# A change to a kernel

A Trainium2 kernel in Tile. Each change is traced through the code before it is run; then its result is given, and at the end why.

## The inputs

From the reference program:

~~~python
kernel_name = 'mk_seq_preln_d1_jaxref_r4_85541d'
_drawn_inputs = setup_inputs
def setup_inputs(seed: int=0):
    np.random.seed(seed)
    _w = jnp.asarray
    def _L0_attn_setup():
        import jax, jax.numpy as jnp
        import numpy as np
        B, T, D, H = (64, 128, 256, 256)
        key = jax.random.key(seed)
        k1, k2, k3 = jax.random.split(key, 3)
        scale = 0.02
        return {'x': jax.random.normal(k1, (B, T, D), dtype=jnp.float32), 'Wi': jax.random.normal(k2, (H, D), dtype=jnp.float32) * scale, 'bi': jnp.zeros((H,), dtype=jnp.float32), 'Wh': jax.random.normal(k3, (H, H), dtype=jnp.float32) * scale, 'bh': jnp.zeros((H,), dtype=jnp.float32)}
    _L0_attn_in = _L0_attn_setup()
    def _L0_ffn_setup():
        import jax, jax.numpy as jnp
        import numpy as np
        B, T, D = (4, 512, 256)
        H, DH, E, SEL = (8, 64, 5, 2)
        def _topk_mask(logits, k):
            _, idx = jax.lax.top_k(logits, k)
            return jnp.sum(jax.nn.one_hot(idx, logits.shape[-1], dtype=logits.dtype), axis=-2)
        key = jax.random.key(seed)
        ks = jax.random.split(key, 7)
        s = 0.02
        x = jax.random.normal(ks[0], (B, T, D), dtype=jnp.float32)
        Wq = jax.random.normal(ks[1], (D, H * DH), dtype=jnp.float32) * s
        Wk = jax.random.normal(ks[2], (D, H * DH), dtype=jnp.float32) * s
        Ws = jax.random.normal(ks[3], (D, H * E), dtype=jnp.float32) * s
        Wd = jax.random.normal(ks[4], (D, H * E), dtype=jnp.float32) * s
        Wv = jax.random.normal(ks[5], (E, D, DH), dtype=jnp.float32) * s
        Wo = jax.random.normal(ks[6], (E, DH, D), dtype=jnp.float32) * s
        return {'x': x, 'Wq': Wq, 'Wk': Wk, 'Ws': Ws, 'Wd': Wd, 'Wv': Wv, 'Wo': Wo}
    _L0_ffn_in = _L0_ffn_setup()
    _d = {'L0_attn_x': _L0_attn_in['x'], 'L0_attn_Wi': _L0_attn_in['Wi'], 'L0_attn_bi': _L0_attn_in['bi'], 'L0_attn_Wh': _L0_attn_in['Wh'], 'L0_attn_bh': _L0_attn_in['bh'], 'L0_ffn_Wq': _L0_ffn_in['Wq'], 'L0_ffn_Wk': _L0_ffn_in['Wk'], 'L0_ffn_Ws': _L0_ffn_in['Ws'], 'L0_ffn_Wd': _L0_ffn_in['Wd'], 'L0_ffn_Wv': _L0_ffn_in['Wv'], 'L0_ffn_Wo': _L0_ffn_in['Wo']}
    _x0 = _d['L0_attn_x']
    _d['L0_attn_x'] = jax.random.normal(jax.random.fold_in(jax.random.key(seed), 1), (2, 2048, 256), dtype=_x0.dtype)
    del _x0
    return _d
def setup_inputs(seed=0):
    import zlib
    import numpy as np
    out = dict(_drawn_inputs(seed))
    spreads = {'L0_attn_bi': (0.0, 0.1), 'L0_attn_bh': (0.0, 0.1)}
    factors = {'L0_ffn_Wq': 8.0,
     'L0_ffn_Wk': 8.0,
     'L0_ffn_Ws': 7.448,
     'L0_ffn_Wd': 5.795,
     'L0_ffn_Wv': 2.752,
     'L0_ffn_Wo': 2.773}
    for name, (base, spread) in spreads.items():
        noise = np.random.default_rng([zlib.crc32(name.encode()), seed]).standard_normal(out[name].shape)
        drawn = base * np.exp(spread * noise) if base else spread * noise
        out[name] = jnp.asarray(drawn.astype(out[name].dtype))
    for name, factor in factors.items():
        out[name] = (out[name] * factor).astype(out[name].dtype)
    return out
~~~

## The kernel

This version passes the check below. Parts that the changes do not touch are left out, as marked.

~~~python
from contextlib import ExitStack
import concourse.bass as bass
import concourse.tile as tile
from concourse import mybir
from concourse.masks import make_identity
from concourse._compat import with_exitstack
F32 = mybir.dt.float32
I32 = mybir.dt.int32
AF = mybir.ActivationFunctionType
ALU = mybir.AluOpType
AX = mybir.AxisListType
P = 128
EPS = 1e-5
PSUM = bass.MemoryType.PSUM
@with_exitstack
def rnn_then_switchhead_kernel(
# ... lines 17 to 28 left out
    Wo: bass.AP,
    out: bass.AP,
):
    nc = tc.nc
    B, T, D = x.shape
    E, _, DH = Wv.shape
    H = Wq.shape[1] // DH
    KC = D // P
    NCH = T // P
    NP = H // 2
    QB = 512
    NQ = T // QB
    QS = QB // P
    ED = E * DH
    HE = H * E
    SCALE = float(DH) ** -0.5
    const = ctx.enter_context(tc.tile_pool(name="const", bufs=1))
    keep = ctx.enter_context(tc.tile_pool(name="keep", bufs=1))
    rw = ctx.enter_context(ExitStack())
    rconst = rw.enter_context(tc.tile_pool(name="rconst", bufs=1))
    xt = []
    for c in range(NCH):
        t = rconst.tile([P, B, D], F32, tag=f"x{c}", name=f"x{c}")
# ... lines 52 to 58 stand in the diff
            out=xt[c], in_=x.rearrange("b (n s) d -> s n b d", s=NCH)[c]
        )
    load_x(0)
    wi = rconst.tile([P, KC, D], F32, name="wi")
    wh = rconst.tile([P, KC, D], F32, name="wh")
    bias = rconst.tile([P, 2, KC], F32, name="bias")
    bsum = rconst.tile([P, KC], F32, name="bsum")
    nc.scalar.dma_start(out=wi, in_=WiT.rearrange("(c p) h -> p c h", p=P))
    nc.scalar.dma_start(out=wh, in_=WhT.rearrange("(c p) h -> p c h", p=P))
    with nc.allow_non_contiguous_dma(reason="two columns of biases"):
        nc.scalar.dma_start(out=bias[:, 0, :], in_=bi.rearrange("(c p) -> p c", p=P))
        nc.scalar.dma_start(out=bias[:, 1, :], in_=bh.rearrange("(c p) -> p c", p=P))
    ident = const.tile([P, P], F32, name="ident")
# ... lines 72 to 94 stand in the diff
    nc.vector.memset(unit, 1.0)
    den_low = const.tile([P, B * H * NQ], F32, name="den_low")
    xT_of = [keep.tile([P, KC, T], F32, name=f"xT{b}") for b in range(B)]
    gates_of = [keep.tile([P, NCH, 2 * HE], F32, name=f"gates{b}") for b in range(B)]
    gl_of = {}
    def new_logits(b, k):
        gl_of[b, k] = keep.tile([P, NCH // 2, 2 * HE], F32, tag=f"gl{k}", name=f"gl{b}_{k}")
    def stats(dst, src):
        nc.vector.bn_stats(dst[0], src)
        nc.vector.bn_aggr(dst[1], dst[0])
    def roots(pool, var, n, nm):
        got = {}
        def begin():
            v = pool.tile([P, n], F32, tag="rt_v", name=f"v{nm}")
            nc.vector.tensor_scalar(v, var, EPS, None, ALU.add)
            half = pool.tile([P, n], I32, tag="rt_i", name=f"i{nm}")
            nc.vector.tensor_scalar(half, v.bitcast(I32), 1, None, ALU.logical_shift_right)
            y = pool.tile([P, n], I32, tag="rt_y", name=f"y{nm}")
            nc.vector.tensor_scalar(y, half, -1.0, float(0x5F3759DF), ALU.mult, ALU.add)
            got["v"], got["y"] = v, y.bitcast(F32)
        def better(k):
            v, y = got["v"], got["y"]
            a = pool.tile([P, n], F32, tag="rt_a", name=f"a{nm}_{k}")
# ... lines 118 to 135 left out
    HN = NCH // 2
# ... lines 137 to 139 left out
    def choose(pool, scratch, b, c0, nm):
        G = 8 * 2 * H
        got = {}
        def pair(d):
            if d == 1:
                got[0] = pool.tile([P, G, E], F32, tag="rank", bufs=1, name=f"rank{nm}")
            rank = got[0]
            if d == 1:
                nc.scalar.copy(rank, base.unsqueeze(1).to_broadcast([P, G, E]))
            g = gl_of[b, c0 // HN].rearrange("p c (g e) -> p (c g) e", e=E)
            w = E - d
            above = scratch([P, G, w], f"ge{nm}_{d}")
            nc.vector.tensor_tensor(above, g[:, :, 0:w], g[:, :, d:], ALU.is_ge)
            nc.vector.tensor_tensor(rank[:, :, d:], rank[:, :, d:], above, ALU.add)
            nc.vector.tensor_tensor(rank[:, :, 0:w], rank[:, :, 0:w], above, ALU.subtract)
        def settle():
            sg = scratch([P, 8, HE], f"sg{nm}")
            nc.scalar.activation(sg, gl_of[b, c0 // HN][:, :, 0:HE], AF.Sigmoid)
            gt = gates_of[b][:, c0 : c0 + 8, :]
            nc.vector.tensor_scalar(
                gt.rearrange("p c (g e) -> p (c g) e", e=E), got[0], 1.5, None, ALU.is_lt
            )
            nc.vector.tensor_tensor(gt[:, :, 0:HE], gt[:, :, 0:HE], sg, ALU.mult)
        return [lambda d=d: pair(d) for d in range(1, E)] + [settle]
    TOL = 4 * 2.0**-23
    S0 = 2
    apart = const.tile([P, 1], F32, name="apart")
    IN = [(0, 2), (2, 2), (4, 4), (8, 4), (12, 4)]
    OUT = [(0, 8), (8, 4), (12, 4)]
    with tc.tile_pool(name="prep", bufs=2) as pp, tc.tile_pool(
        name="lna", bufs=2
    ) as lnp, tc.tile_pool(name="step", bufs=2) as sp, tc.tile_pool(
        name="ps_f", bufs=2, space=PSUM
    ) as ps_f, tc.tile_pool(name="ps_h", bufs=1, space=PSUM) as ps_h, tc.manual_schedule():
# ... lines 174 to 183 left out
                st = lnp.tile([P, 6], F32, tag="st", name=f"sta{c}_{b}")
# ... lines 185 to 191 left out
            nb = lnp.tile([P, n * B], F32, tag="nb", name=f"nba{g}")
# ... lines 193 to 197 left out
            xn = pp.tile([P, B, D], F32, tag="xn", bufs=3, name=f"xn{c}")
# ... lines 199 to 220 left out
            tp = ps_f.tile([P, KC, B, P], F32, tag="tp", name=f"tpa{c}")
# ... lines 222 to 286 left out
        mv2 = lnp.tile([P, NCH, 2], F32, tag="mv2", bufs=1, name="mv2")
        root_of = {}
        def residual(c):
            tp = ps_f.tile([P, B, KC, P], F32, tag="tp", name=f"tpb{c}")
# ... lines 291 to 297 left out
            st = lnp.tile([P, 6], F32, tag="st2", name=f"stb{c}")
            stats((st, mv2[:, c, :]), xt[c][:, 0, :])
            g = group_out[c]
            c0, n = OUT[g]
# ... lines 302 to 307 left out
            nb = lnp.tile([P, n], F32, tag="nb2", name=f"nbb{g}")
            offset(nb, m[:, :, 0], got["y"])
            root_of[g] = (got["y"], nb)
        def norm(c):
            g = group_out[c]
            r, nb = root_of[g]
            k = c - OUT[g][0]
            xn = pp.tile([P, D], F32, tag="xn2", bufs=4, name=f"xn2_{c}")
# ... lines 316 to 324 left out
        def turn(c):
            xn = made.pop(("n", c))
            tp = ps_f.tile([P, KC, P], F32, tag="px", name=f"tpc{c}")
# ... lines 328 to 330 left out
        def logits(c):
            if c % HN == 0:
                new_logits(0, c // HN)
            pg = ps_h.tile([P, 2 * HE], F32, tag="pg", name=f"pg{c}")
# ... lines 335 to 343 left out
        def compare():
# ... lines 345 to 347 left out
            good = sp.tile([P, KC, B, NS], F32, tag="good", bufs=1, name="good")
            nc.vector.tensor_scalar(good, off, TOL, None, ALU.is_le)
            nc.vector.scalar_tensor_tensor(good, off, -TOL, good, ALU.is_ge, ALU.mult)
            count = sp.tile([P, 1], F32, tag="count", bufs=1, name="count")
            nc.vector.tensor_reduce(
                count, good.rearrange("p c b n -> p (c b n)"), AX.X, ALU.add
            )
            nc.vector.tensor_scalar(apart, count, float(N) - 0.5, None, ALU.is_lt)
        jobs = {}
        for c in range(NCH):
            k = 9 + c // 2 if c < 8 else max(OUT[group_out[c]][0] + OUT[group_out[c]][1] + 1, 9 + c // 2)
            k += (c % 2) if c >= 12 else 0
            jobs.setdefault(k, []).append((norm, c))
            jobs.setdefault(k + 1, []).append((turn, c))
            jobs.setdefault(k + 2, []).append((logits, c))
        for k in range(max(jobs) + 1):
            if k < S:
                step_b(k)
            if 1 <= k <= S:
                residual(k - 1)
            for f, c in jobs.get(k, []):
# ... lines 369 to 399 stand in the diff
            for g in range(4):
                o, d0 = g // 2, h * DH + g % 2 * R
                nc.tensor.matmul(
                    pk[g * R : (g + 1) * R],
                    lhsT=wk[:, kc, d0 : d0 + R],
                    rhs=xc[:, kc, c0 // 2 : (c0 + HC) // 2, o, :],
                    start=kc == 0,
                    stop=kc == KC - 1,
                    tile_position=(0, g * R),
                )
# ... lines 410 to 416 stand in the diff
                nc.tensor.matmul(
                    pq[g * R : (g + 1) * R, :],
                    lhsT=wq[:, kc, d0 : d0 + R],
                    rhs=xT_of[b][:, kc, n * QB : (n + 1) * QB],
                    start=kc == 0,
                    stop=kc == KC - 1,
                    tile_position=(0, g * R),
                )
        q = ap.tile([P, QB], F32, tag="q", name=f"q{i}_{part}")
        qs = ap.tile([P, QB], F32, tag="qs", name=f"qs{i}_{part}")
        nc.scalar.mul(q, pq, -SCALE)
        nc.sync.dma_start(out=qs[0:DH, :], in_=q[DH:P, :])
# ... lines 429 to 465 stand in the diff
        pr = xq_of.pop(("p", i, part))
        nc.vector.tensor_reduce(v_of[i][:, 4 * part : 4 * part + 4, :], pr, AX.X, ALU.add)
# ... lines 468 to 474 stand in the diff
                nc.tensor.matmul(
                    ss[g * R : (g + 1) * R, o, :],
                    lhsT=k_of[i][half, c, g * R : (g + 1) * R],
                    rhs=q_of[i, n][o][half, :],
                    start=True,
                    stop=True,
                    tile_position=(o * DH, g * R),
                )
        return ss
    def stage(t, ss):
        u, c = t // HC, t % HC
        if c == 0:
            part_of[u] = ap.tile([P, HC], F32, tag="part", name=f"part{u}")
        p = ap.tile([P, 2, QB], F32, tag="p", bufs=RING, name=f"p{t}")
        nc.vector.tensor_scalar(
            p, ss, 1.0, None, ALU.mult, ALU.min, accum_out=part_of[u][:, c : c + 1]
        )
        ring[t] = p
        if c == HC - 1:
# ... lines 494 to 517 stand in the diff
        if c == 0:
            o_of[u] = ps_o.tile([P, QH], F32, tag="o", name=f"o{u}")
        for o in range(2):
            for g in range(2):
                nc.tensor.matmul(
                    o_of[u][g * DH : (g + 1) * DH, :],
                    lhsT=v_of[i][:, 2 * c + o, :],
                    rhs=ring[t][:, o, g * QH : (g + 1) * QH],
                    start=c == 0 and o == 0,
                    stop=c == HC - 1 and o == 1,
# ... lines 528 to 752 stand in the diff
    with tc.If(flag > 0):
        with tc.tile_pool(name="fr", bufs=1) as fr, tc.tile_pool(
            name="f2", bufs=2
        ) as f2, tc.tile_pool(name="ps_x", bufs=2, space=PSUM) as ps_x:
            def bank(shape, nm):
                return ps_x.tile(shape, F32, tag="x", name=nm)
            wia = fr.tile([P, KC, D], F32, name="wia")
            wha = fr.tile([P, KC, D], F32, name="wha")
            ba = fr.tile([P, 2, KC], F32, name="ba")
# ... lines 762 to 764 left out
            with nc.allow_non_contiguous_dma(reason="two columns of biases"):
                nc.sync.dma_start(out=ba[:, 0, :], in_=bi.rearrange("(c p) -> p c", p=P))
                nc.sync.dma_start(out=ba[:, 1, :], in_=bh.rearrange("(c p) -> p c", p=P))
            nc.vector.tensor_tensor(bs, ba[:, 0, :], ba[:, 1, :], ALU.add)
# ... lines 769 to 772 left out
            def rows_of(c, nm):
                xa = f2.tile([P, B, D], F32, tag="xa", name=f"xa{nm}{c}")
                nc.sync.dma_start(out=xa, in_=x.rearrange("b (n s) d -> s n b d", s=NCH)[c])
                return xa
            def normal(xa, nm):
                mv = f2.tile([P, B, 2], F32, tag="mva", name=f"mv{nm}")
                for b in range(B):
                    st = f2.tile([P, 6], F32, tag="sta", name=f"st{nm}_{b}")
# ... lines 781 to 784 left out
                xn = f2.tile([P, B, D], F32, tag="xna", name=f"xn{nm}")
# ... lines 786 to 795 left out
            for c in range(NCH):
                xn = normal(rows_of(c, "p"), f"fa{c}")
                tp = bank([P, KC, B, P], f"tpf{c}")
# ... lines 799 to 836 left out
            for k in range(2):
                for b in range(B):
                    new_logits(b, k)
                    for c in range(k * HN, (k + 1) * HN):
# ... lines 841 to 844 left out
                        tp = bank([P, KC, P], f"tpg{b}_{c}")
# ... lines 846 to 852 left out
                        st = f2.tile([P, 6], F32, tag="stb", name=f"stg{b}_{c}")
# ... lines 854 to 857 left out
                        xn = f2.tile([P, D], F32, tag="xnb", name=f"xng{b}_{c}")
                        nc.vector.tensor_scalar(
                            xn, xa, mv[:, 0, 0:1], got["y"], ALU.subtract, ALU.mult
                        )
                        tq = bank([P, KC, P], f"tph{b}_{c}")
                        for kc in range(KC):
                            nc.tensor.transpose(
                                tq[:, kc, :], xn[:, kc * P : (kc + 1) * P], ident
                            )
                        nc.vector.tensor_copy(xT_of[b][:, :, c * P : (c + 1) * P], tq)
                        pg = bank([P, 2 * HE], f"pgf{b}_{c}")
                        pv = bank([P, E, DH], f"pvf{b}_{c}")
                        for kc in range(KC):
                            nc.tensor.matmul(
                                pg,
                                lhsT=xT_of[b][:, kc, c * P : (c + 1) * P],
                                rhs=wsd[:, kc, :],
                                start=kc == 0,
                                stop=kc == KC - 1,
                            )
                        for kc in range(KC):
# ... lines 879 to 885 stand in the diff
                        nc.scalar.copy(gl_of[b, k][:, c % HN, :], pg)
                        xe = f2.tile([P, DH, E], F32, tag="xe", name=f"xe{b}_{c}")
                        nc.scalar.copy(xe, pv.rearrange("p e k -> p k e"))
                        nc.sync.dma_start(out=xvd[b, c // 4][:, c % 4], in_=xe)
                    for f in choose(f2, bank, b, k * HN, f"f{b}_{k}"):
                        f()
        with tc.tile_pool(name="rows", bufs=1) as rows, tc.tile_pool(
            name="row2", bufs=2
        ) as row2, tc.tile_pool(name="ps_a", bufs=1, space=PSUM) as ps_a, tc.tile_pool(
            name="ps_b", bufs=2, space=PSUM
        ) as ps_b:
            for b in range(B):
                nc.sync.dma_start(out=gd[:, :, b, :], in_=gates_of[b])
                ya = rows.tile([P, NCH, E, DH], F32, tag="ya", name=f"ya{b}")
                nc.vector.memset(ya, 0.0)
                with tc.For_i(0, H, 1) as h:
                    wqk = rows.tile([P, 2, KC, DH], F32, tag="wqk", name=f"wqk{b}")
                    gv = rows.tile([P, NCH, E], F32, tag="gv", name=f"gv{b}")
                    gm = rows.tile([P, NCH, E], F32, tag="gm", name=f"gm{b}")
                    for j, W in enumerate((Wq, Wk)):
# ... lines 906 to 925 left out
                    for j, f in enumerate((SCALE, 1.0)):
                        for n in range(NQ):
                            pj = ps_b.tile([DH, QB], F32, tag="pj", name=f"pj{b}_{j}_{n}")
# ... lines 929 to 937 left out
                    for c in range(NCH):
# ... lines 939 to 956 left out
                        for j in range(NCH):
                            pt = ps_b.tile([P, P], F32, tag="pj", name=f"pt{b}_{c}_{j}")
                            nc.tensor.transpose(pt, ea[:, j * P : (j + 1) * P], ident)
                            eT = row2.tile([P, P], F32, tag="eT", name=f"eT{b}_{c}_{j}")
                            nc.scalar.copy(eT, pt)
                            nc.tensor.matmul(
# ... lines 963 to 966 left out
                                stop=j == NCH - 1,
                            )
                        ra = row2.tile([P, 1], F32, tag="ra", name=f"ra{b}_{c}")
                        nc.vector.reciprocal(ra, da)
                        mra = row2.tile([P, E], F32, tag="mra", name=f"mra{b}_{c}")
                        nc.vector.tensor_scalar(mra, gm[:, c, :], ra, None, ALU.mult)
                        pra = row2.tile([P, E, DH], F32, tag="pra", name=f"pra{b}_{c}")
                        nc.vector.tensor_tensor(
                            pra,
                            oa.unsqueeze(1).to_broadcast([P, E, DH]),
                            mra.unsqueeze(2).to_broadcast([P, E, DH]),
                            ALU.mult,
# ... lines 979 to 1000 stand in the diff
def kernel(
    L0_attn_x,
    L0_attn_Wi,
    L0_attn_bi,
    L0_attn_Wh,
    L0_attn_bh,
    L0_ffn_Wq,
    L0_ffn_Wk,
# ... lines 1009 to 1012 left out
):
# ... lines 1014 to 1016 left out
    ins = {
        "x": L0_attn_x,
        "WiT": np.asarray(L0_attn_Wi).T,
        "bi": L0_attn_bi,
        "WhT": np.asarray(L0_attn_Wh).T,
# ... lines 1022 to 1042 left out
~~~

## The check

Each version is built for the chip and then run in the instruction-level simulator with its race detector on. The run must end, and the outputs must be finite and agree with the reference within bounds. A version can fail by a data race, a semaphore race, a deadlock, NaN or inf, wrong values, a read of memory that it has not written, or a refusal by the build. The simulator fills memory that was never written with NaN and refuses most reads of bytes that still belong to an earlier tile. Tile gives a tile its slot at its first write; tiles of one tag take their slots in the order in which the code first writes them, while other ready work may be reordered; a deadlock over slots is found when the kernel is built. The race detector takes semaphore waits and drains, with what follows from them, as order. Queue order serves between TensorE's matmuls and transposes, except in the row-tile case below; on another engine it does not order a compute instruction's write after an earlier compute instruction's read, whatever the distance. It also counts as data races, when nothing orders them, two engines on one PSUM bank and 32-partition quadrant, reads included; two matmuls from different row tiles of one tiling mode into one bank and quadrant; and two Pool instructions in which different Q7 cores both read or both write the same 16 partitions, the cores being counted from each operand's start partition. A wait on an engine's compute instruction covers its earlier compute instructions. Most reads of SBUF or PSUM bytes last written under another tensor's name are refused, padding included.

## Change 1, to the kernel above

~~~diff
--- before.py
+++ after.py
@@ -52,7 +52,7 @@
         xt.append(t)
     dram = ctx.enter_context(tc.tile_pool(name="dram", bufs=1, space=bass.MemoryType.DRAM))
     x1d = dram.tile([NCH, P, B, D], F32, name="x1d")
-    yd = dram.tile([B, T // 512, P, 4, E, DH], F32, name="yd")
+    yd = dram.tile([B, T // 512, P, 2, E, 2, DH], F32, name="yd")
     xvd = dram.tile([B, NCH // 4, P, 4, DH, E], F32, name="xvd")
     def load_x(c):
         nc.sync.dma_start(
@@ -72,23 +72,22 @@
     make_identity(nc, ident)
     for c in range(1, NCH):
         load_x(c)
-    wsd = const.tile([P, KC, 2 * HE], F32, name="wsd")
+    wvg = const.tile([P, KC, ED + 2 * HE], F32, name="wvg")
+    wsd = wvg[:, :, ED:]
     nc.scalar.dma_start(out=wsd[:, :, 0:HE], in_=Ws.rearrange("(c p) g -> p c g", p=P))
     nc.scalar.dma_start(out=wsd[:, :, HE:], in_=Wd.rearrange("(c p) g -> p c g", p=P))
     wq = const.tile([P, KC, H * DH], F32, name="wq")
     wk = const.tile([P, KC, H * DH], F32, name="wk")
-    wv = const.tile([P, KC, E, DH], F32, name="wv")
-    wo = const.tile([P, (ED + P - 1) // P, D], F32, name="wo")
+    wo = const.tile([P, E, D], F32, name="wo")
     nc.sync.dma_start(out=wq, in_=Wq.rearrange("(c p) h -> p c h", p=P))
     nc.sync.dma_start(out=wk, in_=Wk.rearrange("(c p) h -> p c h", p=P))
     for kc in range(KC):
         nc.sync.dma_start(
-            out=wv[:, kc], in_=Wv[:, kc * P : (kc + 1) * P, :].rearrange("e p k -> p e k")
+            out=wvg[:, kc, 0:ED].rearrange("p (e k) -> p e k", k=DH),
+            in_=Wv[:, kc * P : (kc + 1) * P, :].rearrange("e p k -> p e k"),
         )
-    wo_rows = Wo.rearrange("e k d -> (e k) d")
-    o_chunks = [(i, min(P, ED - i)) for i in range(0, ED, P)]
-    for i, (r0, n) in enumerate(o_chunks):
-        nc.sync.dma_start(out=wo[0:n, i, :], in_=wo_rows[r0 : r0 + n, :])
+    for g in range(2):
+        nc.sync.dma_start(out=wo[g * DH : (g + 1) * DH], in_=Wo.rearrange("e k d -> k e d"))
     ones32 = const.tile([P, 32], F32, name="ones32")
     nc.vector.memset(ones32, 1.0)
     unit = const.tile([P, 1], F32, name="unit")
@@ -369,31 +368,34 @@
                 f(c)
         compare()
     rw.close()
-    U_T = NCH // 4
-    LE = U_T + 1
-    LAG = U_T + 2
-    RING = 2 * (LAG + 1) + 1
+    RUN = 4
+    U_T = NCH // 2 // RUN
+    LAG = U_T
+    RING = RUN * (LAG + 1) + 2
     TINY = 2.0**-60
     att = ctx.enter_context(ExitStack())
     ap = att.enter_context(tc.tile_pool(name="attn", bufs=2))
-    ps_s = att.enter_context(tc.tile_pool(name="ps_s", bufs=2, space=PSUM))
-    ps_o = att.enter_context(tc.tile_pool(name="ps_o", bufs=2, space=PSUM))
-    ps_m = att.enter_context(tc.tile_pool(name="ps_m", bufs=2, space=PSUM))
+    ps_s = att.enter_context(tc.tile_pool(name="ps_s", bufs=3, space=PSUM))
+    ps_o = att.enter_context(tc.tile_pool(name="ps_o", bufs=1, space=PSUM))
+    ps_m = att.enter_context(tc.tile_pool(name="ps_m", bufs=1, space=PSUM))
     def misc(shape, nm):
         return ps_m.tile(shape, F32, tag="m", name=nm)
+    def wide(nm):
+        return ps_s.tile([P, 2, QB], F32, tag="s", name=nm)
     heads = [(b, h) for b in range(B) for h in range(H)]
     units = [(i, n) for i in range(len(heads)) for n in range(NQ)]
-    NT = len(units) * U_T
+    NU = len(units)
+    HC = NCH // 2
+    NT = NU * HC
     k_of, v_of, q_of, xq_of, y_of = {}, {}, {}, {}, {}
-    ring, part_of, low_of, o_of, es_of = {}, {}, {}, {}, {}
-    HC = NCH // 2
+    ring, part_of, low_of, o_of, es_of, pd_of = {}, {}, {}, {}, {}, {}
     R = 32
     QH = QB // 2
     def keys(i, part):
         b, h = heads[i]
         if part == 0:
             k_of[i] = ap.tile([P, HC, P], F32, tag="k", name=f"k{i}")
-        pk = misc([P, HC // 2, P], f"pk{i}_{part}")
+        pk = wide(f"pk{i}_{part}")[:, 0].rearrange("p (c n) -> p c n", n=P)
         c0 = part * HC
         xc = xT_of[b].rearrange("p k (c o n) -> p k c o n", o=2, n=P)
         for kc in range(KC):
@@ -410,7 +412,7 @@
         nc.scalar.copy(k_of[i][:, c0 // 2 : (c0 + HC) // 2, :], pk)
     def queries(i, part):
         b, h = heads[i]
-        pq = misc([P, QB], f"pq{i}_{part}")
+        pq = wide(f"pq{i}_{part}")[:, 0]
         for kc in range(KC):
             for g in range(4):
                 n, d0 = 2 * part + g // 2, h * DH + g % 2 * R
@@ -429,37 +431,56 @@
         nc.sync.dma_start(out=qs[DH:P, :], in_=q[0:DH, :])
         q_of[i, 2 * part] = (q, qs)
         q_of[i, 2 * part + 1] = (qs, q)
-    def experts(b, c):
-        if c % 4 == 0:
-            xq_of["x", b] = ap.tile([P, 4, DH, E], F32, tag="xw", bufs=1, name=f"xw{b}_{c}")
-        pv = misc([P, E, DH], f"pv{b}_{c}")
-        for kc in range(KC):
-            nc.tensor.matmul(
-                pv.rearrange("p e k -> p (e k)"),
-                lhsT=xT_of[b][:, kc, c * P : (c + 1) * P],
-                rhs=wv[:, kc].rearrange("p e k -> p (e k)"),
-                start=kc == 0,
-                stop=kc == KC - 1,
-            )
-        nc.scalar.copy(xq_of["x", b][:, c % 4], pv.rearrange("p e k -> p k e"))
-        if c % 4 == 3:
-            nc.sync.dma_start(out=xvd[b, c // 4], in_=xq_of["x", b])
+    def experts(b, j):
+        if j % 2 == 0:
+            xq_of["x", b] = ap.tile([P, 4, DH, E], F32, tag="xw", name=f"xw{b}_{j}")
+        xw = xq_of["x", b]
+        lo, hi = (0, ED) if b == 0 else (0, ED + 2 * HE)
+        pv = wide(f"pv{b}_{j}")
+        for o in range(2):
+            c = 2 * j + o
+            for kc in range(KC):
+                nc.tensor.matmul(
+                    pv[:, o, lo:hi],
+                    lhsT=xT_of[b][:, kc, c * P : (c + 1) * P],
+                    rhs=wvg[:, kc, lo:hi],
+                    start=kc == 0,
+                    stop=kc == KC - 1,
+                )
+        nc.scalar.copy(
+            xw[:, 2 * (j % 2) : 2 * (j % 2) + 2],
+            pv[:, :, 0:ED].rearrange("p o (e k) -> p o k e", k=DH),
+        )
+        if b > 0:
+            if 2 * j % HN == 0:
+                new_logits(b, 2 * j // HN)
+            c = 2 * j % HN
+            nc.scalar.copy(gl_of[b, 2 * j // HN][:, c : c + 2, :], pv[:, :, ED:hi])
+        if j % 2:
+            nc.sync.dma_start(out=xvd[b, j // 2], in_=xw)
+            if b == 0:
+                xq_of[0, j // 2] = xw
     def fetch(i, part):
         xq = ap.tile([P, 4, DH, E], F32, tag="xq", bufs=1, name=f"xq{i}_{part}")
         nc.sync.dma_start(out=xq, in_=xvd[heads[i][0], part])
         xq_of[i, part] = xq
+    def gate(i, part):
+        b, h = heads[i]
+        pw = misc([P, 4, E], f"pw{i}_{part}")
+        nc.scalar.copy(pw, gates_of[b][:, 4 * part : 4 * part + 4, h * E : (h + 1) * E])
+        xq_of["w", i, part] = pw
     def mix(i, part):
         b, h = heads[i]
         if part == 0:
             v_of[i] = ap.tile([P, NCH, DH], F32, tag="v", name=f"v{i}")
         w = gates_of[b][:, 4 * part : 4 * part + 4, h * E : (h + 1) * E]
-        pr = ap.tile([P, 4, DH, E], F32, tag="pr", bufs=1, name=f"pr{i}_{part}")
+        tag = "xq" if i == 0 and part % 2 else "pr"
+        pr = ap.tile([P, 4, DH, E], F32, tag=tag, bufs=1, name=f"pr{i}_{part}")
         xq = xq_of.pop((i, part))
         if i == 0:
             nc.gpsimd.tensor_tensor(pr, xq, w.unsqueeze(2).to_broadcast([P, 4, DH, E]), ALU.mult)
         else:
-            pw = misc([P, 4, E], f"pw{i}_{part}")
-            nc.scalar.copy(pw, w)
+            pw = xq_of.pop(("w", i, part))
             nc.vector.tensor_tensor(pr, xq, pw.unsqueeze(2).to_broadcast([P, 4, DH, E]), ALU.mult)
         xq_of["p", i, part] = pr
     def mix_sum(i, part):
@@ -468,7 +489,7 @@
     def scores(t):
         i, n = units[t // HC]
         c = t % HC
-        ss = ps_s.tile([P, 2, QB], F32, tag="s", name=f"s{t}")
+        ss = wide(f"s{t}")
         for g in range(4):
             for o in range(2):
                 half = slice(o * DH, (o + 1) * DH)
@@ -494,24 +515,27 @@
             one = ap.tile([P, 1], F32, tag="one", name=f"one{u}")
             nc.vector.tensor_reduce(one, part_of.pop(u), AX.X, ALU.min)
             part_of["one", u] = one
-    def turn_low(u):
+    def find_low(u):
         pl = misc([P, P], f"pl{u}")
         nc.tensor.transpose(pl, part_of.pop(("one", u)).to_broadcast([P, P]), ident)
-        part_of["pl", u] = pl
-    def spread_low(u):
         low_of[u] = ap.tile([P, 1], F32, tag="low", name=f"low{u}")
-        nc.vector.tensor_reduce(low_of[u], part_of.pop(("pl", u)), AX.X, ALU.min)
+        nc.vector.tensor_reduce(low_of[u], pl, AX.X, ALU.min)
     def exponential(t):
         nc.scalar.activation(ring[t], ring[t], AF.Exp, scale=-1.0, bias=low_of[t // HC])
     def add_up(t):
         u, c = t // HC, t % HC
-        if c == 0:
-            return
-        if c == 1:
-            es_of[u] = ap.tile([P, 2, QB], F32, tag="es", name=f"es{u}")
-        nc.gpsimd.tensor_tensor(
-            es_of[u], ring[t], ring[t - 1] if c == 1 else es_of[u], ALU.add
-        )
+        if c in (1, 6):
+            e = ap.tile([P, 2, QB], F32, tag=f"es{c}", bufs=2 if c == 1 else 1, name=f"es{u}_{c}")
+            nc.gpsimd.tensor_tensor(e, ring[t], ring[t - 1], ALU.add)
+            es_of[u, c] = e
+        elif c in (2, 3, 7):
+            e = es_of[u, 6 if c == 7 else 1]
+            nc.gpsimd.tensor_tensor(e, e, ring[t], ALU.add)
+        elif c == 4:
+            nc.gpsimd.dma_start(out=es_of[u, 1], in_=ring[t], accum_op=ALU.add)
+    def join(u):
+        e = es_of[u] = es_of.pop((u, 1))
+        nc.gpsimd.tensor_tensor(e, e, es_of.pop((u, 6)), ALU.add)
     def products(t):
         u, c = t // HC, t % HC
         i, _ = units[u]
@@ -528,225 +552,277 @@
                 )
         ring.pop(t)
     def take(u):
-        os = ap.tile([P, QH], F32, tag="os", bufs=1, name=f"os{u}")
+        os = ap.tile([P, QH], F32, tag="os", name=f"os{u}")
         nc.scalar.copy(os, o_of.pop(u))
         o_of["s", u] = os
-    def close(u):
-        i, n = units[u]
-        b, h = heads[i]
-        os, es = o_of.pop(("s", u)), es_of.pop(u)
-        pc = misc([P, QB], f"pc{u}")
-        po = pc[:, 0 : QS * DH].rearrange("p (s k) -> p s k", k=DH)
-        pd = pc[:, QS * DH : QS * (DH + R)]
-        pt = pc[:, QS * (DH + R) :]
-        pr = pt.rearrange("p (s r) -> p s r", r=R)[:, :, 0]
-        for s in range(QH // P):
-            nc.tensor.transpose(
-                pc[:, s * P : (s + 1) * P], os[:, s * P : (s + 1) * P], ident
-            )
-        eq = es.rearrange("p o (s g r) -> p o g s r", g=4, r=R)
+    def add_den(pd, src, begin, end):
+        eq = src.rearrange("p o (s g r) -> p o g s r", g=4, r=R)
         for o in range(2):
             for g in range(4):
                 nc.tensor.matmul(
                     pd[g * R : (g + 1) * R, :],
                     lhsT=ones32,
                     rhs=eq[:, o, g],
-                    start=o == 0,
-                    stop=o == 1,
+                    start=begin and o == 0,
+                    stop=end and o == 1,
                     tile_position=(0, g * R),
                 )
+    def turn_result(u):
+        os = o_of.pop(("s", u))
+        po = pd_of[u][:, 0]
+        for s in range(QH // P):
+            nc.tensor.transpose(
+                po[:, s * P : (s + 1) * P], os[:, s * P : (s + 1) * P], ident
+            )
+    def den_place(u):
+        if u not in pd_of:
+            pd_of[u] = wide(f"pc{u}")
+        return pd_of[u][:, 1, 0:P]
+    def denominator(u):
+        add_den(den_place(u), es_of.pop(u), True, True)
+        turn_result(u)
+    def weigh(u):
+        i, n = units[u]
+        b, h = heads[i]
+        pd, pt = pd_of[u][:, 1, 0:P], pd_of[u][:, 1, P : 2 * P]
+        pr = pt.rearrange("p (s r) -> p s r", r=R)[:, :, 0]
         nc.vector.transpose(pt, pd)
         nc.vector.tensor_scalar(
             pr, pr, TINY, None, ALU.max, ALU.min, accum_out=den_low[:, u : u + 1]
         )
         nc.vector.reciprocal(pr, pr)
         mask = gates_of[b][:, n * QS : (n + 1) * QS, HE + h * E : HE + (h + 1) * E]
-        mr = ap.tile([P, QS, E], F32, tag="mr", name=f"mr{u}")
+        mr = ap.tile([P, 2, E, 2], F32, tag="mr", name=f"mr{u}")
         nc.vector.tensor_tensor(
-            mr.rearrange("p (s g) e -> p g s e", g=2),
-            mask.rearrange("p (g s) e -> p g s e", g=2),
-            pr.rearrange("p (g s) -> p g s", g=2).unsqueeze(3).to_broadcast([P, 2, QS // 2, E]),
+            mr,
+            mask.rearrange("p (g s) e -> p s e g", g=2),
+            pr.rearrange("p (g s) -> p s g", g=2).unsqueeze(2).to_broadcast([P, 2, E, 2]),
             ALU.mult,
         )
-        my = ap.tile([P, QS, E, DH], F32, tag="pro", name=f"pro{u}")
+        o_of["m", u] = mr
+    def masked(u, s0, s1):
+        w = s1 - s0
+        po = pd_of[u][:, 0].rearrange("p (s g k) -> p s g k", g=2, k=DH)
+        if s0 == 0:
+            o_of["p", u] = ap.tile([P, 2, E, 2, DH], F32, tag="pro", name=f"pro{u}")
         nc.vector.tensor_tensor(
-            my,
-            po.unsqueeze(2).to_broadcast([P, QS, E, DH]),
-            mr.unsqueeze(3).to_broadcast([P, QS, E, DH]),
+            o_of["p", u][:, s0:s1],
+            po[:, s0:s1].unsqueeze(2).to_broadcast([P, w, E, 2, DH]),
+            o_of["m", u][:, s0:s1].unsqueeze(4).to_broadcast([P, w, E, 2, DH]),
             ALU.mult,
         )
-        o_of["p", u] = my
-    def recall(u):
-        b, n = heads[units[u][0]][0], units[u][1]
-        y_of[b, n] = ap.tile([P, QS, E, DH], F32, tag="y", name=f"y{b}_{n}")
-        nc.sync.dma_start(out=y_of[b, n], in_=yd[b, n])
+        if s1 == 2:
+            pd_of.pop(u)
     def gather(u):
         i, n = units[u]
         b, h = heads[i]
         my = o_of.pop(("p", u))
-        if h == H - 1:
-            nc.vector.tensor_tensor(y_of[b, n], y_of[b, n], my, ALU.add)
-        elif h == 0:
+        if h == 0:
             nc.sync.dma_start(out=yd[b, n], in_=my)
         else:
             nc.gpsimd.dma_start(out=yd[b, n], in_=my, accum_op=ALU.add)
+    def recall(u):
+        b, n = heads[units[u][0]][0], units[u][1]
+        y_of[b, n] = ap.tile([P, 2, E, 2, DH], F32, tag="xw", name=f"y{b}_{n}")
+        nc.sync.dma_start(out=y_of[b, n], in_=yd[b, n])
+    def join_last(u, s0, s1):
+        b, n = heads[units[u][0]][0], units[u][1]
+        y = y_of[b, n][:, s0:s1]
+        nc.vector.tensor_tensor(y, y, o_of["p", u][:, s0:s1], ALU.add)
     mv2 = ap.tile([P, NCH, 2], F32, tag="mv2", bufs=1, name="mv2b")
     later_of = {}
-    def x_fetch(c, nm):
-        xs = ap.tile([P, D], F32, tag="xs", name=f"xs{nm}{c}")
-        nc.sync.dma_start(out=xs, in_=x1d[c, :, 1, :])
-        later_of[nm, c] = xs
-    def x_stats(c):
-        st = ap.tile([P, 6], F32, tag="st2", name=f"st2_{c}")
-        stats((st, mv2[:, c, :]), later_of.pop(("m", c)))
+    def x_fetch(j, nm):
+        xs = ap.tile([P, 2, D], F32, tag="xs", name=f"xs{nm}{j}")
+        nc.sync.dma_start(
+            out=xs, in_=x1d[2 * j : 2 * j + 2, :, 1, :].rearrange("c p d -> p c d")
+        )
+        later_of[nm, j] = xs
+    def x_stats(j):
+        xs = later_of.pop(("m", j))
+        for o in range(2):
+            st = ap.tile([P, 6], F32, tag="st2", name=f"st2_{j}_{o}")
+            stats((st, mv2[:, 2 * j + o, :]), xs[:, o, :])
     root_got, root_ops = roots(ap, mv2[:, :, 1], NCH, "c")
     def x_offset():
         nb = ap.tile([P, NCH], F32, tag="nb2", bufs=1, name="nb2b")
         offset(nb, mv2[:, :, 0], root_got["y"])
         root_got["nb"] = nb
-    def x_norm(c):
-        xs = later_of.pop(("n", c))
-        xn = ap.tile([P, D], F32, tag="xn2", name=f"xn2b_{c}")
-        nc.scalar.activation(
-            xn,
-            xs,
-            AF.Identity,
-            scale=root_got["y"][:, c : c + 1],
-            bias=root_got["nb"][:, c : c + 1],
+    def x_norm(j):
+        xs = later_of.pop(("n", j))
+        xn = ap.tile([P, 2, D], F32, tag="xn2", bufs=1, name=f"xn2b_{j}")
+        for o in range(2):
+            c = 2 * j + o
+            nc.scalar.activation(
+                xn[:, o, :],
+                xs[:, o, :],
+                AF.Identity,
+                scale=root_got["y"][:, c : c + 1],
+                bias=root_got["nb"][:, c : c + 1],
+            )
+        later_of["x", j] = xn
+    def x_turn(j):
+        xn = later_of.pop(("x", j))
+        tp = wide(f"tpd{j}")[:, :, 0 : KC * P].rearrange("p o (k n) -> p o k n", n=P)
+        for o in range(2):
+            for kc in range(KC):
+                nc.tensor.transpose(tp[:, o, kc, :], xn[:, o, kc * P : (kc + 1) * P], ident)
+        nc.scalar.copy(
+            xT_of[1][:, :, 2 * j * P : (2 * j + 2) * P].rearrange("p k (o n) -> p o k n", n=P), tp
         )
-        later_of["x", c] = xn
-    def x_turn(c):
-        xn = later_of.pop(("x", c))
-        tp = misc([P, KC, P], f"tpd{c}")
-        for kc in range(KC):
-            nc.tensor.transpose(tp[:, kc, :], xn[:, kc * P : (kc + 1) * P], ident)
-        nc.scalar.copy(xT_of[1][:, :, c * P : (c + 1) * P], tp)
-    def x_logits(c):
-        if c % HN == 0:
-            new_logits(1, c // HN)
-        pg = misc([P, 2 * HE], f"pgb{c}")
-        for kc in range(KC):
-            nc.tensor.matmul(
-                pg,
-                lhsT=xT_of[1][:, kc, c * P : (c + 1) * P],
-                rhs=wsd[:, kc, :],
-                start=kc == 0,
-                stop=kc == KC - 1,
-            )
-        nc.scalar.copy(gl_of[1, c // HN][:, c % HN, :], pg)
-    yT_of = {}
-    def turn_out(b, c):
-        place = c % 2 * 2 + c % QS // 2
-        yf = y_of[b, c // QS][:, place].rearrange("p e k -> p (e k)")
-        py = misc([P, len(o_chunks), P], f"py{b}_{c}")
-        for k, (r0, m) in enumerate(o_chunks):
-            nc.tensor.transpose(py[0:m, k, :], yf[:, r0 : r0 + m], ident)
-        yT = ap.tile([P, len(o_chunks), P], F32, tag="yT", bufs=1, name=f"yT{b}_{c}")
-        full = sum(m == P for _, m in o_chunks)
-        nc.scalar.copy(yT[:, 0:full, :], py[:, 0:full, :])
-        for k, (r0, m) in enumerate(o_chunks):
-            if m < P:
-                nc.scalar.copy(yT[0:m, k, :], py[0:m, k, :])
-        z = ap.tile([P, D], F32, tag="z", name=f"z{b}_{c}")
-        nc.sync.dma_start(out=z, in_=x1d[c, :, b, :])
-        yT_of[b, c] = (yT, z)
-    def project_out(b, c):
-        yT, z = yT_of.pop((b, c))
-        pz = misc([P, D], f"pz{b}_{c}")
-        for k, (r0, m) in enumerate(o_chunks):
-            nc.tensor.matmul(
-                pz,
-                lhsT=yT[0:m, k, :],
-                rhs=wo[0:m, k, :],
-                start=k == 0,
-                stop=k == len(o_chunks) - 1,
-            )
-        nc.vector.tensor_tensor(z, pz, z, ALU.add)
-        nc.sync.dma_start(out=out[b].rearrange("(n s) d -> s n d", s=NCH)[c], in_=z)
-    first, before, behind = {}, {}, {}
-    def at(table, T, f, *a):
-        table.setdefault(T, []).append(lambda: f(*a))
-    H_T = NQ * U_T
+    z_of, yT_of = {}, {}
+    def rows_out(x, b, n, j):
+        c0 = n * QS + j
+        return x[c0 : c0 + QS // 2 + 1 : QS // 2].rearrange("c p d -> p c d")
+    def turn_out(b, n, j):
+        y = y_of[b, n]
+        py = wide(f"py{b}_{n}_{j}").rearrange("p o (a n) -> p (o a) n", n=P)
+        for e in range(E):
+            nc.tensor.transpose(py[:, e, :], y[:, j, e].rearrange("p g k -> p (g k)"), ident)
+        yT = ap.tile([P, E, P], F32, tag="yT", name=f"yT{b}_{n}_{j}")
+        nc.scalar.copy(yT, py[:, 0:E, :])
+        yT_of[b, n, j] = yT
+    def fetch_out(b, n, j):
+        z = ap.tile([P, 2, D], F32, tag="z", name=f"z{b}_{n}_{j}")
+        nc.sync.dma_start(out=z, in_=rows_out(x1d[:, :, b, :], b, n, j))
+        z_of[b, n, j] = z
+    def project_out(b, n, j):
+        yT, z = yT_of.pop((b, n, j)), z_of.pop((b, n, j))
+        pz = wide(f"pz{b}_{n}_{j}")
+        for e in range(E):
+            for g in range(2):
+                half = slice(g * DH, (g + 1) * DH)
+                nc.tensor.matmul(
+                    pz[:, g, 0:D],
+                    lhsT=yT[half, e, :],
+                    rhs=wo[half, e, :],
+                    start=e == 0,
+                    stop=e == E - 1,
+                    tile_position=(g * DH, 0),
+                )
+        nc.vector.tensor_tensor(z, pz[:, :, 0:D], z, ALU.add)
+        nc.sync.dma_start(
+            out=rows_out(out[b].rearrange("(n s) d -> s n d", s=NCH), b, n, j), in_=z
+        )
+    head, one, two, vec = {}, {}, {}, {}
+    def at(table, W, f, *a):
+        table.setdefault(W, []).append(lambda: f(*a))
+    H_W = NQ * U_T
+    for j, f in enumerate(choose(ap, misc, 0, 0, "a0") + choose(ap, misc, 0, HN, "a1")):
+        at(vec, j // 5, f)
+        if j % 5 == 4:
+            for part in (j // 5 * 2, j // 5 * 2 + 1):
+                at(vec, j // 5, mix, 0, part)
+                at(one, j // 5 + 1, mix_sum, 0, part)
     for i, (b, h) in enumerate(heads):
-        T0 = i * H_T
+        W0 = i * H_W
         if i > 0:
-            at(before, T0 - 2 * U_T + 1, keys, i, 0)
-            at(before, T0 - 2 * U_T + 3, queries, i, 0)
-            at(before, T0 - U_T + 1, keys, i, 1)
-        at(before, T0 + 1, queries, i, 1)
-        if i == 0:
-            for c in range(NCH):
-                at(behind, c // 4, experts, 0, c)
-            for j, f in enumerate(choose(ap, misc, 0, 0, "a0") + choose(ap, misc, 0, HN, "a1")):
-                at(behind, j // 3, f)
+            at(one, W0 - 6, keys, i, 0)
+            at(one, W0 - 4, keys, i, 1)
+            at(one, W0 - 2, queries, i, 0)
+        at(one, W0, queries, i, 1)
         for part in range(4):
-            T = T0 + U_T * (part - 3) if i > 0 else T0 + part
-            D1 = i > 0
-            if i == 1:
-                T = (8, 10, 12, 16)[part]
-            at(behind, T - 1 if D1 else T + 2, fetch, i, part)
-            at(behind, T + 1 if D1 else T + 3, mix, i, part)
-            at(behind, T + 2 if D1 else T + 4, mix_sum, i, part)
-        if h == H - 3 and b + 1 < B:
-            for c in range(NCH):
-                at(behind, T0 + c, experts, b + 1, c)
-    for c in range(NCH):
-        at(behind, 8 + c, x_fetch, c, "m")
-        at(behind, 10 + c, x_stats, c)
-        at(behind, 30 + 2 * c, x_fetch, c, "n")
-        at(before, 32 + 2 * c, x_norm, c)
-        at(behind, 33 + 2 * c, x_turn, c)
-        at(behind, 34 + 2 * c, x_logits, c)
+            if i > 0:
+                W = max(3, W0 - 6 + 2 * part)
+                at(one if W == 3 else head, W - 1, fetch, i, part)
+                at(one, W, gate, i, part)
+                at(vec, W, mix, i, part)
+                at(vec, W, mix_sum, i, part)
+            else:
+                at(two, part // 2, experts, 0, 2 * part)
+                at(two, part // 2, experts, 0, 2 * part + 1)
+    for j in range(NCH // 2):
+        at(head, 4 + j, x_fetch, j, "m")
+        at(vec, 6 + j, x_stats, j)
+        at(head, 17 + 2 * j, x_fetch, j, "n")
+        at(one, 19 + 2 * j, x_norm, j)
+        at(two, 20 + 2 * j, x_turn, j)
+        at(two, 21 + 2 * j, experts, 1, j)
     for j, f in enumerate(root_ops + [x_offset]):
-        at(behind, 27 + j // 2, f)
+        at(vec, 15 + j // 2, f)
     for k in range(2):
         for j, f in enumerate(choose(ap, misc, 1, k * HN, f"b{k}")):
-            at(behind, 51 + 16 * k + j, f)
+            at(vec, 29 + 8 * k + j, f)
     for u, (i, n) in enumerate(units):
         b, h = heads[i]
-        T1 = (u + 1) * U_T
-        at(first, T1, turn_low, u)
-        at(before, T1, spread_low, u)
-        at(before, T1 + LAG, take, u)
-        at(before, T1 + LAG + 1, close, u)
-        at(behind, T1 + LAG + 2, gather, u)
-        if h == H - 1:
-            at(behind, T1 + LAG - 2, recall, u)
-            for s in range(QS):
-                at(behind, T1 + LAG + 3 + s, turn_out, b, n * QS + s)
-                at(before, T1 + LAG + 4 + s, project_out, b, n * QS + s)
+        W = U_T * u + LAG
+        if u == NU - 1:
+            continue
+        at(head, W, find_low, u)
+        at(head, W + 2, join, u)
+        at(one, W + 3, denominator, u)
+        at(vec, W + 3, weigh, u)
+        at(vec, W + 3, masked, u, 0, 2)
+        if h < H - 1:
+            at(one, W + 4, gather, u)
+        else:
+            at(head, W + 2, recall, u)
+            at(vec, W + 4, join_last, u, 0, 2)
+            for j in range(2):
+                at(head, W + 4 + j, fetch_out, b, n, j)
+                at(two, W + 5 + j, turn_out, b, n, j)
+                at(two, W + 6 + j, project_out, b, n, j)
+    def check():
+        worst = ap.tile([P, 1], F32, tag="one", name="worst")
+        nc.vector.tensor_reduce(worst, den_low, AX.X, ALU.min)
+        low = ap.tile([P, 1], F32, tag="low", name="low_den")
+        nc.vector.tensor_scalar(low, worst, TINY, None, ALU.is_le)
+        nc.vector.tensor_tensor(low, low, apart, ALU.add)
+        pf = ps_m.tile([1, 1], F32, tag="m", name="pf")
+        nc.tensor.matmul(pf, lhsT=low, rhs=unit, start=True, stop=True)
+        redo = ap.tile([1, 1], I32, tag="redo", name="redo")
+        nc.vector.tensor_scalar(redo, pf, 0.5, None, ALU.is_gt)
+        return redo
     with tc.manual_schedule():
         keys(0, 0)
         queries(0, 0)
         keys(0, 1)
-        for T in range(NT + LAG + U_T + 5):
-            new = [t for t in (2 * T, 2 * T + 1) if T < NT]
-            exp = [t for t in (2 * (T - LE), 2 * (T - LE) + 1) if 0 <= t < 2 * NT]
-            old = [t for t in (2 * (T - LAG), 2 * (T - LAG) + 1) if 0 <= t < 2 * NT]
-            for t in exp:
+        last = NU - 1
+        b, n = heads[units[last][0]][0], units[last][1]
+        NW = NT // RUN
+        for W in range(NW + LAG):
+            new = [t for t in range(RUN * W, RUN * (W + 1)) if t < NT]
+            old = [t for t in range(RUN * (W - LAG), RUN * (W - LAG + 1)) if t >= 0]
+            for f in head.pop(W, []):
+                f()
+            if W == NW:
+                recall(last)
+                find_low(last)
+            for t in old:
                 exponential(t)
-                add_up(t)
+                if t // HC < last:
+                    add_up(t)
             for t in new:
-                ss = scores(t)
-                stage(t, ss)
+                stage(t, scores(t))
+            for f in one.pop(W, []):
+                f()
             for t in old:
+                if t // HC == last:
+                    c = t % HC
+                    add_den(den_place(last), ring[t], c == 0, c == HC - 1)
                 products(t)
-            for f in first.pop(T, []):
+            if old and W % U_T:
+                take(old[0] // HC)
+            for f in two.pop(W, []):
                 f()
-            for f in before.pop(T, []):
+            for f in vec.pop(W, []):
                 f()
-            for f in behind.pop(T, []):
-                f()
-        assert not first and not before and not behind
-    worst = ap.tile([P, 1], F32, tag="one", name="worst")
-    nc.vector.tensor_reduce(worst, den_low, AX.X, ALU.min)
-    low = ap.tile([P, 1], F32, tag="low", name="low_den")
-    nc.vector.tensor_scalar(low, worst, TINY, None, ALU.is_le)
-    nc.vector.tensor_tensor(low, low, apart, ALU.add)
-    pf = ps_m.tile([1, 1], F32, tag="m", name="pf")
-    nc.tensor.matmul(pf, lhsT=low, rhs=unit, start=True, stop=True)
-    redo = ap.tile([1, 1], I32, tag="one", name="redo")
-    nc.vector.tensor_scalar(redo, pf, 0.5, None, ALU.is_gt)
+        weigh(last)
+        turn_result(last)
+        for j in range(2):
+            fetch_out(b, n, j)
+            masked(last, j, j + 1)
+            join_last(last, j, j + 1)
+        redo = check()
+        W = NW + LAG
+        while head or one or two or vec:
+            for table in (head, one, two, vec):
+                for f in table.pop(W, []):
+                    f()
+            W += 1
+        for j in range(2):
+            turn_out(b, n, j)
+        for j in range(2):
+            project_out(b, n, j)
     flag = nc.values_load(redo[0:1, 0:1], min_val=0, max_val=1)
     att.close()
     gd = dram.tile([P, NCH, B, 2 * HE], F32, name="gd")
@@ -879,7 +955,7 @@
                             nc.tensor.matmul(
                                 pv.rearrange("p e k -> p (e k)"),
                                 lhsT=xT_of[b][:, kc, c * P : (c + 1) * P],
-                                rhs=wv[:, kc].rearrange("p e k -> p (e k)"),
+                                rhs=wvg[:, kc, 0:ED],
                                 start=kc == 0,
                                 stop=kc == KC - 1,
                             )
@@ -979,22 +1055,21 @@
                         )
                         nc.vector.tensor_tensor(ya[:, c], ya[:, c], pra, ALU.add)
                 for c in range(NCH):
-                    yf = ya[:, c].rearrange("p e k -> p (e k)")
-                    pya = ps_b.tile([P, len(o_chunks), P], F32, tag="pj", name=f"pya{b}_{c}")
-                    yTa = row2.tile([P, len(o_chunks), P], F32, tag="yTa", name=f"yTa{b}_{c}")
+                    yTa = row2.tile([DH, E, P], F32, tag="yTa", name=f"yTa{b}_{c}")
                     za = row2.tile([P, D], F32, tag="za", name=f"za{b}_{c}")
                     nc.sync.dma_start(out=za, in_=x1d[c, :, b, :])
-                    for k, (r0, m) in enumerate(o_chunks):
-                        nc.tensor.transpose(pya[0:m, k, :], yf[:, r0 : r0 + m], ident)
-                        nc.scalar.copy(yTa[0:m, k, :], pya[0:m, k, :])
+                    for e in range(E):
+                        pya = ps_b.tile([DH, P], F32, tag="pj", name=f"pya{b}_{c}_{e}")
+                        nc.tensor.transpose(pya, ya[:, c, e, :], ident)
+                        nc.scalar.copy(yTa[:, e, :], pya)
                     pza = ps_a.tile([P, D], F32, tag="oa", name=f"pza{b}_{c}")
-                    for k, (r0, m) in enumerate(o_chunks):
+                    for e in range(E):
                         nc.tensor.matmul(
                             pza,
-                            lhsT=yTa[0:m, k, :],
-                            rhs=wo[0:m, k, :],
-                            start=k == 0,
-                            stop=k == len(o_chunks) - 1,
+                            lhsT=yTa[:, e, :],
+                            rhs=wo[0:DH, e, :],
+                            start=e == 0,
+                            stop=e == E - 1,
                         )
                     nc.vector.tensor_tensor(za, pza, za, ALU.add)
                     nc.sync.dma_start(out=out[b].rearrange("(n s) d -> s n d", s=NCH)[c], in_=za)
~~~

### Trace

1. Diff, in order.
 - `yd` becomes [.., 2, E, 2, DH]. `wvg` merges expert and gate weights. `wo` becomes [P, E, D], with Wo in both partition halves.
 - Constants: RUN=4, U_T=2, LAG=2, RING=14. PSUM pools: ps_s 3, ps_o 1, ps_m 1.
 - `keys`, `queries`, `experts`, `scores` use `wide` (tag "s"). `mix` may use tag "xq", and `gate` writes `pw` (tag "m").
 - `find_low` is fused. `add_up` splits into es1/es6 plus an accumulating DMA, followed by `join`.
 - `close` is split into `denominator`, `weigh`, `masked`. `recall` puts y in tag "xw"; `join_last` is new.
 - x work goes in pairs. `turn_out`, `fetch_out` (tag "z") and `project_out` handle chunk pairs.
 - The schedule has tables head/one/two/vec, special handling of the last unit, and `check()` before the leftover tables.
 - The fallback uses `wvg` and a per-expert output projection.

2. PSUM space. [P,2,512] fp32 is 4 KiB, two banks; 3 × 2 + 1 + 1 = 8 banks, exactly the size. Expert output is ED+2·HE = 320+80 = 400 columns in bank o, within 512. Fits.

3. Do row tiles collide in `project_out`? `tile_position=(g * DH, 0)` goes with `pz[:, g, 0:D]`; g=0 and g=1 are different banks. The Trainium skill's PSUM page objects only to different row tiles in one bank. In `turn_out`, e=0..3 fill bank 0 and e=4 bank 1, all 128 rows. Closed.

4. Layout. `os` rows are (g,k) and columns (s, query), so `po` after transpose is s·128+g·64+k for chunk 2g+s. `mask` uses "(g s)" in the same way. `rows_out` takes c0 = 4n+j and c0+2, matching s=j and g=0,1. `yT` rows g·64+k meet `wo[half]`, filled for both halves. Values agree. After broadcast, `masked` reads po as w, E and merged (g k), and mr as merged (w e g) and k; the output is contiguous. Three free dimensions suffice.

5. Are all eight exponentials summed? c=1 adds 0 and 1; 2 and 3 add in place; 4 goes by `accum_op` from the gpsimd queue, which the Trainium skill's DMA page allows there; 6 adds 5 and 6; 7 is added; `join` adds es6. The accumulate and `join` touch the same tile, so Tile orders them. Closed.

6. Ring: at trip W the live tiles are 4(W-2)..4W+3, twelve of fourteen, before `products` frees four. Closed. `v`: `mix_sum(i,0)` is at vec[8i-6]; the last product of head i-2 falls at W=8i-7. Closed.

7. Tag "xq", bufs=1. Head 1 part 0 has W=3, so its fetch is in one[2] and its mix in vec[3]. Part 1 has W=4 and its fetch is in head[3], ahead of that mix in code. Is this a cycle? The fetch sits on the sync queue and waits for a Vector read; between head[3] and vec[3] nothing on Vector needs a later sync DMA. With each engine keeping its own order, no cycle. The same holds for `x_fetch(2,"m")` at head[6] before `x_stats(0)` at vec[6].

8. The tail. NU=64, NT=512, NW=128; the loop runs W=0..129. For u, W=2u+2. Units 60..63 have h=H-1.
 - y60: `recall` head[124], `turn_out` two[127], two[128].
 - y61: `recall` head[126], `join_last` vec[128], `turn_out` two[129], two[130].
 - y62: `recall` head[128].
 - y63: `recall(last)` at W==128, directly after that head table.
 All four have tag "xw" in pool `attn` with bufs=2.

9. Which slot can y63 take? y62 takes y60's after two[128]. y63 then needs y61's, whose last reader is `turn_out(61-th unit, j=1)` at two[130]. Index 130 is beyond the loop and runs only in `while head or one or two or vec`, after `redo = check()`.

10. Can the tensor queue reach that transpose? Before it stands `nc.tensor.matmul(pf, lhsT=low, rhs=unit, ...)` in `check`. `low` is written by Vector after `join_last(last, j, j + 1)`, which reads `y_of[b, n]` of y63. That read needs the `recall(last)` DMA, the DMA needs y61's slot, the slot needs the transpose behind `pf`. The cycle is: recall(63) → turn_out(61,1) → pf → low → join_last(63) → recall(63). It closes even with every engine independent, provided each keeps its code order under `tc.manual_schedule()`.

11. Does a second tag close too? Tag "z", bufs=2: z61_0 head[128], z61_1 head[129], then z63_0 and z63_1 by `fetch_out(b, n, j)` after the loop, then z62_0 at head[130]. z63_0 and z63_1 occupy both slots when z62_0 is first written, and are freed only by `project_out` of the last unit at the very end. Vector's add of `project_out(62,0)` in two[132] needs z62_0 and comes before the last unit's add. That is an independent cycle.

12. Could tag "s" matter at the tail? pc63 is taken at W=128 and pc62 at W=129; the third slot serves `project_out` and `turn_out` in turn. With a free pool this holds. It is less decisive than the two cycles above.

13. Weighing. Arithmetic, banks and the main trips hold. Steps 10 and 11 each give a slot wait that no engine can satisfy while queues keep their code order, independent of timing, and the build's slot search would meet it before any run. The remaining doubt is whether the manual schedule may move the transposes ahead of `pf`; the printed lines give no such move. The forecast is a deadlock over slots in the tail.

Verdict before the run: it deadlocks (chance of passing: 14 in 100).

### Result

The version deadlocked.

~~~text
DeadlockException: Deadlock detected!
Tile z0_1_0_7953 (needed by I-7954, InstDMACopy from kernel.py::686) is waiting for a slot of tag 'z' of pool 'attn' (bufs=2); all of that tag's slots are held by z0_0_0_7752, z0_0_1_7853.
Tile s270_8340 (needed by I-8341, InstMatmult from kernel.py::496) is waiting for a slot of tag 's' of pool 'ps_s' (bufs=3); all of that tag's slots are held by pz0_1_0_8280, s268_8318, s269_8329.
If the tiles on a line above must be live at the same time, raise bufs= for their tag or give some of them another tag.
  line 1114, in kernel: with tile.TileContext(nc) as tc:
~~~

## Trying a fix

The message's z0_1_0 needs a z slot; z0_0_0 and z0_0_1 hold both. For u=28, W=58: fetches stand in head[62] and head[63], and the first projection in two[64]. z0_1_0 is fetched in head[64], ahead of that projection's store, which frees z0_0_0 from behind it on the same sync queue. The added `at(head, W + 4 + j, fetch_out, b, n, j)` sets this off. s270 follows: pz0_1_0 awaits z0_1_0, and s268 and s269 queue behind its Vector add. A repair must limit z to two live tiles; fetching one trip later adds no storage. At the end, z63 must follow the leftovers. Step 10's y63 cycle remains too; tag "xq" has its size and is idle after vec[120].

~~~diff
--- before.py
+++ after.py
@@ -624,5 +624,6 @@
     def recall(u):
         b, n = heads[units[u][0]][0], units[u][1]
-        y_of[b, n] = ap.tile([P, 2, E, 2, DH], F32, tag="xw", name=f"y{b}_{n}")
+        tag, bufs = ("xq", 1) if u == NU - 1 else ("xw", 2)
+        y_of[b, n] = ap.tile([P, 2, E, 2, DH], F32, tag=tag, bufs=bufs, name=f"y{b}_{n}")
         nc.sync.dma_start(out=y_of[b, n], in_=yd[b, n])
     def join_last(u, s0, s1):
@@ -759,5 +760,5 @@
             at(vec, W + 4, join_last, u, 0, 2)
             for j in range(2):
-                at(head, W + 4 + j, fetch_out, b, n, j)
+                at(head, W + 5 + j, fetch_out, b, n, j)
                 at(two, W + 5 + j, turn_out, b, n, j)
                 at(two, W + 6 + j, project_out, b, n, j)
@@ -810,5 +811,4 @@
         turn_result(last)
         for j in range(2):
-            fetch_out(b, n, j)
             masked(last, j, j + 1)
             join_last(last, j, j + 1)
@@ -821,4 +821,5 @@
             W += 1
         for j in range(2):
+            fetch_out(b, n, j)
             turn_out(b, n, j)
         for j in range(2):
~~~

Each z is now fetched in the trip before its projection, so the store two tiles back precedes the next fetch, also among the leftovers. The last y takes the free "xq" slot, so `check()` no longer waits for a transpose behind it. No storage is added. The risk is a fault hidden so far: trips after 67, the tag "s" order at the tail, or a race. The counted orders close, so passing is likelier than not. Chance of passing: 77 in 100.

The patched version passed the check.

The pass confirms that the patch cures the fault for the check; it was not run on a chip. The "xq" hunk was not tested alone. Each z fetch loses one trip of lead, and the last unit's fetches now follow the leftovers. Two phrases overreach: "must limit z to two live tiles" and "z63 must follow the leftovers" name one way, since more slots or another tag could also break the z cycle.

## Why change 1 failed

The deciding rule is that a queue keeps its code order under `tc.manual_schedule()`, while a tile's first write waits for the last reader of the slot it reuses. It comes from the code's manual schedule and the build's message. A load that stands ahead of the slot-freeing store on its own queue therefore closes a cycle without any other engine.

Before the change, `turn_out` fetched z from the table `behind`, and `project_out` stored it from `before` one trip later. With two slots and one fetch a trip, each store stood a trip ahead of the fetch that reused its slot.

On a chip. The build stops while the instructions are being ordered, so no program exists and nothing reaches a chip.

The trace in hindsight. The forecast of a deadlock was right, but the build stopped at another place and by another chain: in the main loop, for b=0, while steps 8 to 13 looked for it in the tail.

Step 11 came nearest, naming tag "z". Its "z63_0 and z63_1 occupy both slots when z62_0 is first written" is false: z63_0 gets no slot, because z61_0's store in two[130] stands behind z63_0's fetch on sync. Step 13's "a deadlock over slots in the tail" is false as to the place where the build stopped, and its "main trips hold" is false for trip 64. Step 7 tested sync order for "xq" and "xs" but not for "z".

Step 10's "xw" cycle follows from the printed order, though no run showed it. The patched version has neither tail fault: the last y uses tag "xq", so `check()` can stay before the leftovers, and the last fetches come after them.

To carry over. When loads and stores of one tag share an issuing queue in a hand-ordered schedule, list the first writes and last readers per trip. The load that reuses a slot must be emitted after the store that frees it, at the first group of units as well as at the tail.
